# A change to a kernel

A Trainium2 kernel in raw Bass. Each change is traced through the code before it is run; then its result is given, and at the end why.

## The inputs

The reference program's inputs, by name, type and shape:

~~~text
L0_attn_a_x: float32 [16, 256, 128]
L0_attn_a_w_q: float32 [16, 64, 128]
L0_attn_a_w_k: float32 [16, 64, 128]
L0_attn_a_w_v: float32 [16, 64, 128]
L0_attn_a_w_o: float32 [128, 1024]
L0_attn_b_Wq: float32 [128, 1024]
L0_attn_b_Wk: float32 [128, 1024]
L0_attn_b_Wv: float32 [128, 1024]
L0_attn_b_Wpost: float32 [1024, 128]
L0_ffn_Wr: float32 [128, 16]
L0_ffn_Wg: float32 [16, 128, 64]
L0_ffn_Wu: float32 [16, 128, 64]
L0_ffn_Wd: float32 [16, 64, 128]
L0_ffn_Sg: float32 [128, 128]
L0_ffn_Su: float32 [128, 128]
L0_ffn_Sd: float32 [128, 128]
~~~

## The kernel

This version passes the check below. Parts that the changes do not touch are left out, as marked.

~~~python
from contextlib import ExitStack
import concourse.bass as bass
from concourse import mybir
F32 = mybir.dt.float32
F32R = mybir.dt.float32r
BF16 = mybir.dt.bfloat16
I32 = mybir.dt.int32
ALU = mybir.AluOpType
ACT = mybir.ActivationFunctionType
AX = mybir.AxisListType
P = 128
BATCH, SEQ = 16, 256
TILES = SEQ // P
HEADS, DH = 16, 64
PAIRS = HEADS // 2
EXPERTS = 16
EPS = 1e-5
SCALE = 1.0 / 8.0
NEG = -3.0e38
V_PARTS = 4
# ... lines 21 to 24 left out
FTOK = 512
FTILES = FTOK // P
FUNITS = BATCH * SEQ // FTOK
FPAIRS = EXPERTS // 2
FBLOCKS = FPAIRS + 1
DOWN_LAG = 4
HIGH_LAG = 2
# ... lines 32 to 35 left out
    def __init__(self, it, c, first=False, last=False, end=False):
        self.it, self.c, self.first, self.last, self.end = it, c, first, last, end
# ... lines 38 to 44 left out
def each_unit(eng, units, body):
    body(Unit(0, 0, first=True))
    with eng.Fori(0, (units - 2) // 2) as it:
        body(Unit(it, 1))
        body(Unit(it, 2))
    body(Unit((units - 2) // 2, 1, last=True))
# ... lines 51 to 74 left out
def build_program(nc, x_in, wq_a, wk_a, wv_a, wo_a, wq_b, wk_b, wv_b, wo_b, wr, wg, wu, wd, sg, su, sd, out):
    ctx = ExitStack()
    with ctx:
        def sb(name, shape, dt=F32):
            return ctx.enter_context(nc.sbuf_tensor(name, shape, dt))
        def sem(name):
            return ctx.enter_context(nc.semaphore(name))
# ... lines 82 to 87 left out
        m_hi = sb("m_hi", [P, HEADS, P], F32R)
        m_lo = sb("m_lo", [P, HEADS, P], F32R)
# ... lines 90 to 106 left out
        wide = sb("wide", [P, 4, HEADS * DH])
# ... lines 108 to 111 left out
        cat = sb("cat", [P, 2, PAIRS, SEQ])
# ... lines 113 to 118 left out
        xn = sb("xn", [P, FTILES, P])
        stats = sb("stats", [P, FTILES, 6])
        moments = sb("moments", [P, 3, FTILES])
        var = sb("var", [P, FTILES])
        newton = sb("newton", [P, 3, FTILES])
        prob_r = sb("prob_r", [P, 4, FTILES, EXPERTS])
        prob_w = sb("prob_w", [P, FTILES, EXPERTS + TOP8])
        rest_w = sb("rest_w", [P, FTILES, EXPERTS + TOP8])
        carrier = sb("carrier", [P, 1])
        top = sb("top", [P, 4, FTILES])
        top8 = sb("top8", [P, FTILES, TOP8])
        cw_parts = sb("cw_parts", [P, FTILES, P // EXPERTS, EXPERTS], BF16)
        cw_t = sb("cw_t", [3 * EXPERTS, 2, FTOK], BF16)
        values = wide[:, :, :].rearrange("p (s t) n -> p s t n", s=2)
        flat = wide[:, :, :].rearrange("p a n -> p (a n)")
# ... lines 134 to 137 left out
        hid_lo = cat_lo[:, :, :].rearrange("p a n -> p (a n)")[:, 0:3 * FTOK].rearrange("p (r n) -> p r n", r=3)
        banks = [ctx.enter_context(nc.psum_tensor(f"bank{i}", [P, 512], F32)) for i in range(8)]
        proj, score, turn, side = banks[0:2], banks[2:4], banks[4:6], banks[7]
        heads_out = banks[6]
        gate, up, spread, misc, acc = banks[0:2], banks[2:4], (banks[4], banks[7]), banks[5], banks[6]
        misc_b = misc[:, :].bitcast(BF16)
        loaded_x = sem("loaded_x")
        loaded_a = sem("loaded_a")
        loaded_b = sem("loaded_b")
        loaded_f = sem("loaded_f")
        stored = sem("stored")
        consts = sem("consts")
        prep_made = sem("prep_made")
        prep_hi = sem("prep_hi")
        prep_lo = sem("prep_lo")
        prep_turned = sem("prep_turned")
# ... lines 154 to 165 left out
        xn_done = sem("xn_done")
# ... lines 167 to 184 left out
        fxn_done = sem("fxn_done")
# ... lines 186 to 192 left out
        def side_use(layer, unit, event):
# ... lines 194 to 199 left out
            if unit.first:
                return start + NEXT_USES + pos
            return unit.count(SIDE_USES, start + 2 * NEXT_USES - SIDE_USES + pos)
        LAYER_USES = BATCH * SIDE_USES
        def before_layer(eng, layer):
            eng.wait_ge(side_free, LAYER_USES * (layer + 1))
        def turned(layer, k, q):
            at = (k * TILES + q - (0 if layer else k)) * P
            return slice(at, at + P)
        END = Unit(BATCH // 2, 0, end=True)
        FEND = Unit(FUNITS // 2, 0, end=True)
        FL = FUNITS * MISC_USES
        def misc_use(layer, unit, what):
            if unit is None:
                return FL * layer + ("x", "logits").index(what)
            if unit.end:
                return FL * (layer + 1) - 1
            order = ("cw", "out") if unit.last else ("cw", "x", "logits", "out")
            if unit.first:
                return FL * layer + 2 + order.index(what)
            return unit.count(MISC_USES, FL * layer + 1 + order.index(what))
        def weights_before(layer, unit, f):
            return unit.count(FPAIRS, FUNITS * FPAIRS * layer + (f if f >= 0 else f + 1))
# ... lines 223 to 228 stand in the diff
                q_rows, k_rows = raw_a[:, 0, :], raw_a[:, 1, :]
                for c in range(2):
                    jobs.append((("turn", [raw_a[:, 2, (4 * c + j) * P:(4 * c + j + 1) * P] for j in range(4)]), None, 1.0,
                                 v_hi[:, c * 512:(c + 1) * 512], v_lo[:, c * 512:(c + 1) * 512]))
                for c in range(2):
                    jobs.append((("turn", [raw_a[:, 3, (4 * c + j) * P:(4 * c + j + 1) * P] for j in range(4)]), None, 1.0,
# ... lines 235 to 241 stand in the diff
                for c in range(2):
# ... lines 243 to 254 stand in the diff
            for w, (hi, lo) in enumerate(((g_hi, g_lo), (u_hi, u_lo), (d_hi, d_lo))):
                for a, b in ((0, 4), (4, 8), (8, 9)):
                    jobs.append((None, raw_f[:, w, a:b, :].rearrange("p a n -> p (a n)"), 1.0,
                                 hi[:, a:b, :].rearrange("p a n -> p (a n)"), lo[:, a:b, :].rearrange("p a n -> p (a n)")))
# ... lines 259 to 264 stand in the diff
            made = MADE_START[stage]
            for i, (work, _, _, hi, _) in enumerate(JOBS[stage]):
                if work is None:
                    continue
                bank = banks[i % 4]
                if i >= 4 and JOBS[stage][i - 4][0] is not None:
                    eng.wait_ge(prep_lo, JOB_START[stage] + i - 3)
                for j, piece in enumerate(work[1]):
                    dst = bank[:, j * P:(j + 1) * P]
                    if work[0] == "turn":
                        last = eng.transpose(dst, piece, ident[:, :])
                    else:
                        last = eng.matmul(dst, piece[0], piece[1], start=True, stop=True)
                made += 1
                last.then_inc(prep_made, 1)
        def job_source(stage, i):
            work, src, _, hi, _ = JOBS[stage][i]
            if work is None:
                return src
# ... lines 284 to 298 stand in the diff
        def prepared(eng, stage):
            eng.wait_ge(prep_lo, JOB_START[stage] + len(JOBS[stage]))
        def turn_raw_pe(eng):
# ... lines 302 to 324 stand in the diff
            for w, part in enumerate((sg, su, sd)):
                eng.dma_start(raw_f[:, w, FPAIRS, :], part).then_inc(loaded_f, 16)
            eng.dma_start(raw_r[:, :], wr).then_inc(loaded_f, 16)
            for w, part in enumerate((wq_b, wk_b, wv_b)):
                eng.dma_start(raw_b[:, w, :], part).then_inc(loaded_b, 16)
            eng.dma_start(raw_b[:, 3, :].rearrange("p (j n) -> p j n", n=P), wo_b.rearrange("(j p) n -> p j n", p=P)).then_inc(loaded_b, 16)
            o_tiles = out.rearrange("b (t p) d -> p (b t) d", p=P)
            for w in range(FUNITS):
                done = FL + 2 + MISC_USES * (w + 1) + (3 if w < FUNITS - 2 else 1) if w < FUNITS - 1 else 2 * FL
                eng.wait_ge(misc_free, done)
                eng.dma_start(o_tiles[:, FTILES * w:FTILES * (w + 1), :], x[:, FTILES * w:FTILES * (w + 1), :]).then_inc(stored, 16)
            eng.wait_ge(stored, 16 * FUNITS)
        @block.gpsimd
        def _(eng):
# ... lines 339 to 351 left out
            for part in range(3):
                view = select[:, :, :].rearrange("p a (g f) -> p a g f", g=2)
                eng.affine_select(out=view, in_=view, compare_op=ALU.not_equal, fill=1.0, base=-EXPERTS * part,
                                  pattern=[[-2, FPAIRS], [-1, 2], [0, DH]], channel_multiplier=1).then_inc(consts, 1)
                eng.wait_ge(consts, 10 + part + 1)
            def scale(layer, unit, h):
# ... lines 358 to 362 left out
                else:
                    for t in range(TILES):
                        part = probs[:, h % 4, t, 0:(t + 1) * P]
                        last = eng.tensor_tensor(part, part, rec[:, h % 4, t:t + 1].to_broadcast([P, (t + 1) * P]), ALU.mult)
                last.then_inc(scaled, 1)
            def split(layer, unit, c, wait_out):
# ... lines 369 to 376 left out
                eng.tensor_tensor(cat_hi[:, c, :], cat[:, slot, c, :], zero[:, :].to_broadcast([P, SEQ]), ALU.subtract).then_inc(cat_hi_done, 1)
# ... lines 378 to 380 left out
            def pool_attention(layer):
                for h in range(S_AHEAD - 1):
                    scale(layer, Unit(0, 0), h)
                def unit_work(unit):
# ... lines 385 to 397 left out
            def pool_ffn(layer):
                def unit_work(unit):
# ... lines 400 to 411 left out
        def _(eng):
            eng.dma_start(raw_a[:, 2, :].rearrange("p (j d) -> p j d", d=P), wv_a.rearrange("(j g) v d -> (g v) j d", g=2)).then_inc(loaded_a, 16)
            eng.dma_start(raw_a[:, 3, :], wo_a).then_inc(loaded_a, 16)
            def take_x(layer, unit, slot):
                eng.wait_ge(side_made, side_use(layer, unit, ("x_t", 0)) + 1)
                eng.activation(xt_hi[:, slot, 0:SEQ], side[:, 0:SEQ], ACT.Copy).then_inc(xt_hi_done, 1)
# ... lines 418 to 421 left out
            def take_y(layer, unit, h):
                n = unit.count(HEADS, BATCH * HEADS * layer + h)
                eng.wait_ge(y_made, n + 1)
                eng.activation(y_hi[:, h % 2, :], proj[h % 2][:, 0:SEQ], ACT.Copy).then_inc(y_hi_done, 1)
            def exps(layer, unit, h):
                n = unit.count(HEADS, BATCH * HEADS * layer + h)
                eng.wait_ge(max_done, n + 1)
                for t in range(TILES):
# ... lines 430 to 433 left out
            def take_heads(layer, unit, p):
                eng.wait_ge(heads_made, unit.count(PAIRS, BATCH * PAIRS * layer + p) + 1)
                if p == 0:
                    wait(eng, cat_lo_done, unit.count(PAIRS, BATCH * PAIRS * layer - PAIRS))
                slot = unit.par if p >= 0 else 1 - unit.par
                eng.activation(cat[:, slot, p % PAIRS, :], heads_out[:, 0:SEQ], ACT.Copy).then_inc(heads_taken, 1)
            def gelu(unit):
                slot = 1 - unit.par
                eng.wait_ge(heads_taken, unit.count(PAIRS, BATCH * PAIRS))
                for half in range(2):
                    part = cat[:, slot, 4 * half:4 * half + 4, :]
                    eng.activation(part, part, ACT.Gelu).then_inc(gelu_done, 1)
            def take_out(layer, unit):
                eng.wait_ge(side_made, side_use(layer, unit, ("out", 0)) + 1)
                eng.activation(out_s[:, :], side[:, 0:SEQ], ACT.Copy).then_inc(side_free, 1)
# ... lines 449 to 454 stand in the diff
                    if e == "y":
                        take_y(layer, start, i)
                    elif e == "scores":
                        exps(layer, start, i)
                def unit_work(unit):
                    for h, step in enumerate(attention_stream(unit.first, unit.last)):
                        if ("out", O_PARTS - 1) in step:
                            take_out(layer, unit)
                        for i in range(V_PARTS):
# ... lines 464 to 470 left out
                            take_heads(layer, unit, h // 2 - 1)
                        if layer and not unit.first and h == 1:
# ... lines 473 to 483 stand in the diff
                    eng.activation(xt_hi[:, slot, :], misc[:, :], ACT.Copy).then_inc(fxt_hi_done, 1)
                def router(unit):
                    eng.wait_ge(misc_free, misc_use(layer, unit, "logits") + 1)
                    eng.activation(prob_r[:, 1, :, :], prob_r[:, 0, :, :], ACT.Exp).then_inc(router_exp, 1)
                def take_cw(unit, slot):
                    use_no = misc_use(layer, unit, "cw")
                    eng.wait_ge(misc_made, use_no + 1)
                    eng.activation(cw_t[:, slot, :], misc_b[0:3 * EXPERTS, 0:FTOK], ACT.Copy).then_inc(misc_free, 1)
                def silus(unit, f):
                    k = unit.count(FBLOCKS, FUNITS * FBLOCKS * layer + f)
# ... lines 494 to 497 left out
                def high(unit, f):
                    k = unit.count(FBLOCKS, FUNITS * FBLOCKS * layer + f)
                    slot = (unit.par * FBLOCKS + f) % 3
                    if f % FBLOCKS == FBLOCKS - 1:
                        eng.wait_ge(gated, k + 1)
                    else:
                        eng.wait_ge(weighted, weights_before(layer, unit, f) + 1)
                    wait(eng, down_made, k - 2)
                    eng.activation(hid_hi[:, slot, :], hid[:, slot, :], ACT.Copy).then_inc(hid_hi_done, 1)
# ... lines 507 to 514 stand in the diff
                            take_fout(unit)
                        silus(unit, f)
                        if f >= HIGH_LAG or not unit.first:
                            high(unit, f - HIGH_LAG)
                        if f == 0:
                            take_cw(unit, unit.par)
                        if f == 3 and not unit.last:
# ... lines 522 to 544 stand in the diff
                wait(eng, side_free, side_use(layer, unit, event))
            def three(dst, a_hi, a_lo, b_hi, b_lo, start=True, stop=True, masked=None):
                eng.matmul(dst, a_hi, b_hi, start=start, stop=False)
# ... lines 548 to 551 left out
            def attention(layer):
                def x_t(unit, number):
                    claim(layer, unit, ("x_t", 0))
                    eng.wait_ge(xn_done, number)
                    for t in range(TILES):
                        last = eng.transpose(side[:, t * P:(t + 1) * P], xn[:, t, :], ident[:, :])
                    last.then_inc(side_made, 1)
# ... lines 559 to 564 left out
                def y(unit, h):
                    n = unit.count(HEADS, BATCH * HEADS * layer + h)
                    slot = (unit.par + h // HEADS) % 2
# ... lines 568 to 593 left out
                def av(unit, p):
                    wait(eng, heads_taken, unit.count(PAIRS, BATCH * PAIRS * layer + p))
                    eng.wait_ge(turn_done, unit.count(HEADS, BATCH * HEADS * layer + 2 * p + 2))
                    slot = unit.par if p >= 0 else 1 - unit.par
                    for k in range(TILES):
                        q0 = 0 if layer else k * P
                        for g in range(2):
                            h = (2 * p + g) % HEADS
                            last = eng.matmul(heads_out[DH * g:DH * g + DH, q0:SEQ],
                                              values[:, slot, k, h * DH:(h + 1) * DH],
                                              probs_t[:, h % 4, turned(layer, k, q0 // P).start:turned(layer, k, TILES - 1).stop], start=(k == 0), stop=(k == TILES - 1),
# ... lines 605 to 616 left out
                def out_t(unit):
                    claim(layer, unit, ("out_t", 0))
                    for t in range(TILES):
                        last = eng.transpose(side[:, t * P:(t + 1) * P], out_s[:, t * P:(t + 1) * P], ident[:, :])
                    last.then_inc(side_made, 1)
                start = Unit(0, 0, first=True)
                for e, i in PROLOGUE:
                    if e == "x_t":
# ... lines 625 to 634 stand in the diff
                            if e == "probs_t":
                                probs_turned(unit, i)
                            elif e == "y":
# ... lines 638 to 642 left out
                            elif e == "out":
                                out(unit, i, unit.count(PAIRS, BATCH * PAIRS * layer - PAIRS))
                            elif e == "out_t":
                                out_t(unit)
                            elif e == "x_t":
                                x_t(unit, unit.count(1, BATCH * layer + 2))
                            else:
# ... lines 650 to 658 stand in the diff
                    wait(eng, misc_free, no)
                    eng.wait_ge(fxn_done, number)
                    for t in range(FTILES):
                        last = eng.transpose(misc[:, t * P:(t + 1) * P], xn[:, t, :], ident[:, :])
                    last.then_inc(misc_made, 1)
                def logits(unit, slot):
                    no = misc_use(layer, unit, "logits")
                    eng.wait_ge(misc_free, no)
                    for t in range(FTILES):
                        tok = slice(t * P, (t + 1) * P)
                        last = three(misc[:, t * EXPERTS:(t + 1) * EXPERTS], xt_hi[:, slot, tok], xt_lo[:, slot, tok],
                                     r_hi[:, :], r_lo[:, :])
                    last.then_inc(misc_made, 1)
                def cw_turned(unit, number):
# ... lines 673 to 675 left out
                    for t in range(FTILES):
# ... lines 677 to 693 left out
                def down(unit, f):
                    k = unit.count(FBLOCKS, FUNITS * FBLOCKS * layer + f)
                    slot = (unit.par * FBLOCKS + f) % 3
                    f %= FBLOCKS
                    if f == 0:
                        wait(eng, fout_done, unit.count(1, FUNITS * layer))
                    eng.wait_ge(hid_lo_done, k + 1)
                    three(acc[:, :], d_hi[:, f, :], d_lo[:, f, :], hid_hi[:, slot, :], hid_lo[:, slot, :],
                          start=(f == 0), stop=(f == FBLOCKS - 1)).then_inc(down_made, 1)
                def out_t(unit, number):
                    no = misc_use(layer, unit, "out")
                    eng.wait_ge(misc_free, no)
                    eng.wait_ge(fout_done, number)
# ... lines 707 to 714 stand in the diff
                        if f == 0:
                            cw_turned(unit, unit.count(1, FUNITS * layer + 1))
                        else:
                            spreads(unit, f - 1)
                        if f >= DOWN_LAG or not unit.first:
                            down(unit, f - DOWN_LAG)
                        if not unit.last:
                            if f == 2:
                                x_t(unit, unit.count(1, FUNITS * layer + 2))
                            if f == 4:
# ... lines 725 to 749 stand in the diff
                def __init__(self):
                    self.base, self.k = 0, 0
                def at(self, value):
                    self.base, self.k = value, 0
# ... lines 754 to 757 left out
            chain = Chain()
            def tiles_of(unit, ahead, tiles):
                if unit is None:
                    return x[:, 0:tiles, :]
                at = unit.count(tiles, ahead * tiles)
                return x[:, at:at + tiles, :] if isinstance(at, int) else x[:, bass.ds(at, tiles), :]
            NORM_PARTS = 5
            NORM = 16
            def normalise(src, tiles, part, done):
                mean, diff, both = (moments[:, i, 0:tiles] for i in range(3))
                v, r, a, b = var[:, 0:tiles], newton[:, 0, 0:tiles], newton[:, 1, 0:tiles], newton[:, 2, 0:tiles]
                if part == 0:
                    for t in range(tiles):
                        last = eng.bn_stats(stats[:, t, :], src[:, t, :])
                    chain.link(last)
                    even, odd = stats[:, 0:tiles, 1], stats[:, 0:tiles, 4]
                    eng.tensor_tensor(mean, even, odd, ALU.add)
                    eng.tensor_tensor(diff, even, odd, ALU.subtract)
                    chain.link(eng.tensor_tensor(both, stats[:, 0:tiles, 2], stats[:, 0:tiles, 5], ALU.add))
                    eng.tensor_scalar(mean, mean, 0.5, None, ALU.mult)
                    chain.link(eng.scalar_tensor_tensor(out=diff, in0=diff, scalar=0.25, in1=diff, op0=ALU.mult, op1=ALU.mult))
                    chain.link(eng.scalar_tensor_tensor(out=both, in0=both, scalar=1.0 / P, in1=diff, op0=ALU.mult, op1=ALU.add))
                if part == 1:
                    chain.link(eng.tensor_scalar(v, both, EPS, None, ALU.add))
                    chain.link(eng.tensor_scalar(a.bitcast(I32), v.bitcast(I32), 1, None, ALU.logical_shift_right))
                    chain.link(eng.tensor_scalar(r.bitcast(I32), a.bitcast(I32), -1.0, float(0x5F3759DF), ALU.mult, ALU.add))
                if part in (1, 2, 3):
                    chain.link(eng.scalar_tensor_tensor(out=a, in0=r, scalar=-0.5, in1=r, op0=ALU.mult, op1=ALU.mult))
                    chain.link(eng.tensor_tensor(b, a, v, ALU.mult))
                    chain.link(eng.scalar_tensor_tensor(out=r, in0=b, scalar=1.5, in1=r, op0=ALU.add, op1=ALU.mult))
                if part == 4:
                    for t in range(tiles):
                        last = eng.tensor_scalar(xn[:, t, :], src[:, t, :], mean[:, t:t + 1], r[:, t:t + 1],
                                                 ALU.subtract, ALU.mult)
                    last.then_inc(done, 1)
            def add_normalised(layer, unit, tiles, number):
                if layer:
                    eng.wait_ge(xn_done, number)
                    chain.link(eng.tensor_tensor(tiles, tiles, xn[:, 0:TILES, :], ALU.add))
# ... lines 797 to 809 left out
            def maxima(layer, unit, h):
                n = unit.count(HEADS, BATCH * HEADS * layer + h)
                eng.wait_ge(score_made, n + 1)
                if layer:
                    last = eng.tensor_reduce(negmax[:, h % 4, :], score[h % 2][:, :].rearrange("p (t k) -> p t k", t=TILES),
                                             AX.X, ALU.max, negate=True)
                else:
                    for t in range(TILES):
# ... lines 818 to 820 left out
            def reciprocals(layer, unit, h):
                eng.wait_ge(exp_done, unit.count(HEADS, BATCH * HEADS * layer + h) + 1)
                eng.reciprocal(rec[:, h % 4, :], sums[:, h % 4, :]).then_inc(rec_done, 1)
            def take_probs(layer, unit, h):
                n = unit.count(HEADS, BATCH * HEADS * layer + h)
                eng.wait_ge(turn_made, n + 1)
                cols = turned(layer, TILES - 1, TILES - 1).stop
                eng.tensor_copy(probs_t[:, h % 4, 0:cols], turn[h % 2][:, 0:cols]).then_inc(turn_done, 1)
            def add_out(layer, unit, tiles):
# ... lines 830 to 846 stand in the diff
                    elif e == "scores":
                        maxima(layer, start, i)
                        if i:
                            reciprocals(layer, start, i - 1)
                def unit_work(unit):
                    for h, step in enumerate(attention_stream(unit.first, unit.last)):
# ... lines 853 to 855 left out
                        if h + S_AHEAD - 1 < HEADS or not unit.last:
# ... lines 857 to 859 left out
                        if h == 0:
                            chain.at(unit.count(per, links + per))
                        if h < NORM_PARTS and not unit.last:
# ... lines 863 to 876 stand in the diff
                       .then_inc(misc_free, 1)
                def shift_logits(unit):
                    eng.wait_ge(misc_made, misc_use(layer, unit, "logits") + 1)
                    lg = misc[:, 0:FTILES * EXPERTS].rearrange("p (t e) -> p t e", e=EXPERTS)
                    chain.link(eng.tensor_reduce(top[:, 0, :], lg, AX.X, ALU.max))
                    eng.tensor_tensor(prob_r[:, 0, :, :], lg, wide_top(0), ALU.subtract).then_inc(misc_free, 1)
                def wide_top(i):
                    return top[:, i, :].unsqueeze(2).to_broadcast([P, FTILES, EXPERTS])
                e, kept = prob_r[:, 1, :, :], prob_r[:, 2, :, :]
                p, rest = prob_w[:, :, 0:EXPERTS], rest_w[:, :, 0:EXPERTS]
                def router_softmax(number):
                    eng.wait_ge(router_exp, number)
                    chain.link(eng.tensor_reduce(top[:, 0, :], e, AX.X, ALU.add))
                    chain.link(eng.reciprocal(top[:, 1, :], top[:, 0, :]))
                    chain.link(eng.tensor_tensor(p, e, wide_top(1), ALU.mult))
                def carry_wait():
                    eng.memset(carrier[:, :], 0.0)
                def router_pick():
                    carry_wait()
                    for t in range(FTILES):
                        last = eng.max(out=top8[:, t, :], in_=prob_w[:, t, 0:EXPERTS])
                    chain.link(last)
                    chain.link(eng.memset(top8[:, :, 2:TOP8], NONE))
                    carry_wait()
                    for t in range(FTILES):
                        last = eng.match_replace(out=rest_w[:, t, :], in_to_replace=top8[:, t, :],
                                                 in_values=prob_w[:, t, :], imm_value=0.0)
                    chain.link(last)
                def router_parts():
                    chain.link(eng.tensor_tensor(kept, p, rest, ALU.subtract))
                    parts = [cw_parts[:, :, i, :] for i in range(3)]
                    chain.link(eng.tensor_copy(parts[0], kept))
                    chain.link(eng.tensor_tensor(kept, kept, parts[0], ALU.subtract))
                    chain.link(eng.tensor_copy(parts[1], kept))
                    eng.tensor_tensor(parts[2], kept, parts[1], ALU.subtract).then_inc(cw_done, 1)
                def hidden(unit, f):
                    k = unit.count(FBLOCKS, FUNITS * FBLOCKS * layer + f)
# ... lines 914 to 919 left out
                def weigh(unit, f):
                    slot = (unit.par * FBLOCKS + f) % 3
                    eng.wait_ge(spread_made, weights_before(layer, unit, f) + 1)
                    eng.wait_ge(gated, unit.count(FBLOCKS, FUNITS * FBLOCKS * layer + f) + 1)
                    eng.tensor_tensor(hid[:, slot, :], spread[f % 2][:, :], hid[:, slot, :], ALU.mult).then_inc(weighted, 1)
                def add_fout(unit, tiles):
                    eng.wait_ge(misc_made, misc_use(layer, unit, "out") + 1)
# ... lines 927 to 954 stand in the diff
                            add_fout(unit, tiles_of(unit, -1, FTILES))
                        if f:
# ... lines 957 to 962 stand in the diff
                            shift_logits(unit)
                        if more and f == 6:
                            router_pick()
# ... lines 966 to 987 stand in the diff
def kernel(**inputs):
    import numpy as _np
# ... lines 990 to 994 left out
    for name in _INS:
        a = _np.ascontiguousarray(inputs[name])
        arrays[f"in_{name}"] = a
        args.append(nc.dram_tensor(f"in_{name}", a.shape, _mybir.dt.from_np(a.dtype), kind="ExternalInput").ap())
    y = nc.dram_tensor("out_x", (BATCH, SEQ, P), _mybir.dt.float32, kind="ExternalOutput").ap()
# ... lines 1000 to 1002 left out
~~~

## The check

Each version is built for the chip and then run in the instruction-level simulator with its race detector on. The run must end, and the outputs must be finite and agree with the reference within bounds. A version can fail by a data race, a semaphore race, a deadlock, NaN or inf, wrong values, a read of memory that it has not written, or a refusal by the build. The simulator fills memory that was never written with NaN and refuses most reads of bytes that still belong to an earlier tile.

## Change 1, to the kernel above

~~~diff
--- before.py
+++ after.py
@@ -223,6 +223,7 @@
         def before_ffn_end(eng, layer):
             eng.wait_ge(misc_free, FL * (layer + 1))
         raw_a = wide
+        raw_turned = cat[:, 0, :, :].rearrange("p a n -> p (a n)")
         def attention_jobs(layer):
             jobs = []
             if layer == 0:
@@ -235,7 +236,14 @@
                                  o_hi[:, 4 * c:4 * c + 4, :].rearrange("p a n -> p (a n)"),
                                  o_lo[:, 4 * c:4 * c + 4, :].rearrange("p a n -> p (a n)")))
             else:
-                q_rows, k_rows = wide[:, 0, :], wide[:, 1, :]
+                q_rows, k_rows = raw_turned[:, 0:HEADS * DH], raw_turned[:, HEADS * DH:2 * HEADS * DH]
+            for c in range(4):
+                heads = [8 * (c // 2) + 2 * j + c % 2 for j in range(4)]
+                pairs = [(q_rows[DH * (h % 2):DH * (h % 2) + DH, (h // 2) * P:(h // 2 + 1) * P],
+                          k_rows[DH * (h % 2):DH * (h % 2) + DH, (h // 2) * P:(h // 2 + 1) * P]) for h in heads]
+                jobs.append((("product", pairs), None, SCALE,
+                             m_hi[:, heads[0]:heads[-1] + 1:2, :], m_lo[:, heads[0]:heads[-1] + 1:2, :]))
+            if layer:
                 for c in range(2):
                     jobs.append((None, raw_b[:, 2, c * 512:(c + 1) * 512], 1.0,
                                  v_hi[:, c * 512:(c + 1) * 512], v_lo[:, c * 512:(c + 1) * 512]))
@@ -243,12 +251,6 @@
                     jobs.append((None, raw_b[:, 3, c * 512:(c + 1) * 512], 1.0,
                                  o_hi[:, 4 * c:4 * c + 4, :].rearrange("p a n -> p (a n)"),
                                  o_lo[:, 4 * c:4 * c + 4, :].rearrange("p a n -> p (a n)")))
-            for c in range(4):
-                heads = [8 * (c // 2) + 2 * j + c % 2 for j in range(4)]
-                pairs = [(q_rows[DH * (h % 2):DH * (h % 2) + DH, (h // 2) * P:(h // 2 + 1) * P],
-                          k_rows[DH * (h % 2):DH * (h % 2) + DH, (h // 2) * P:(h // 2 + 1) * P]) for h in heads]
-                jobs.append((("product", pairs), None, SCALE,
-                             m_hi[:, heads[0]:heads[-1] + 1:2, :], m_lo[:, heads[0]:heads[-1] + 1:2, :]))
             return jobs
         def ffn_jobs():
             jobs = []
@@ -259,6 +261,7 @@
             jobs.append((None, raw_r[:, :], 1.0, r_hi[:, :], r_lo[:, :]))
             return jobs
         JOBS = [attention_jobs(0), ffn_jobs(), attention_jobs(1)]
+        PRODUCTS = 4
         JOB_START = [0, len(JOBS[0]), len(JOBS[0]) + len(JOBS[1])]
         MADE_START = [0, len(JOBS[0]), len(JOBS[0])]
         def prep_pe(eng, stage):
@@ -284,15 +287,13 @@
             if work[0] == "product":
                 return banks[i % 4][:, :].rearrange("p (a n) -> p a n", a=4)
             return banks[i % 4][:, :]
-        def prep_act(eng, stage):
-            made = MADE_START[stage]
-            for i, (work, _, scale, hi, _) in enumerate(JOBS[stage]):
+        def prep_act(eng, stage, first=0, last=None):
+            for i, (work, _, scale, hi, _) in list(enumerate(JOBS[stage]))[first:last]:
                 if work is not None:
-                    made += 1
-                    eng.wait_ge(prep_made, made)
+                    eng.wait_ge(prep_made, MADE_START[stage] + i + 1)
                 eng.activation(hi, job_source(stage, i), ACT.Copy, scale=scale).then_inc(prep_hi, 1)
-        def prep_dve(eng, stage):
-            for i, (work, _, scale, hi, lo) in enumerate(JOBS[stage]):
+        def prep_dve(eng, stage, first=0, last=None):
+            for i, (work, _, scale, hi, lo) in list(enumerate(JOBS[stage]))[first:last]:
                 eng.wait_ge(prep_hi, JOB_START[stage] + i + 1)
                 eng.scalar_tensor_tensor(out=lo, in0=job_source(stage, i), scalar=scale, in1=hi.bitcast(F32),
                                          op0=ALU.mult, op1=ALU.subtract).then_inc(prep_lo, 1)
@@ -302,23 +303,21 @@
             eng.wait_ge(loaded_b, 4 * 16)
             for c in range(4):
                 for j in range(4):
-                    last = eng.transpose(banks[4 + c][:, j * P:(j + 1) * P],
+                    last = eng.transpose(banks[c][:, j * P:(j + 1) * P],
                                          raw_b[:, c // 2, ((c % 2) * 4 + j) * P:((c % 2) * 4 + j + 1) * P], ident[:, :])
                 last.then_inc(prep_turned, 1)
-            eng.wait_ge(prep_turned, 8)
         def turn_raw_act(eng):
-            eng.wait_ge(loaded_b, 4 * 16)
             for c in range(4):
                 eng.wait_ge(prep_turned, 4)
-                eng.activation(wide[:, c // 2, (c % 2) * 512:(c % 2 + 1) * 512], banks[4 + c][:, :], ACT.Copy)\
+                eng.activation(raw_turned[:, c * 512:(c + 1) * 512], banks[c][:, :], ACT.Copy)\
                    .then_inc(prep_turned, 1)
         @block.sync
         def _(eng):
             x_tiles = x_in.rearrange("b (t p) d -> p (b t) d", p=P)
+            eng.dma_start(x[:, 0:TILES, :], x_tiles[:, 0:TILES, :]).then_inc(loaded_x, 16)
             eng.dma_start(raw_a[:, 0, :].rearrange("p (j d) -> p j d", d=P), wq_a.rearrange("(j g) q d -> (g q) j d", g=2)).then_inc(loaded_a, 16)
             eng.dma_start(raw_a[:, 1, :].rearrange("p (j d) -> p j d", d=P), wk_a.rearrange("(j g) q d -> (g q) j d", g=2)).then_inc(loaded_a, 16)
-            eng.dma_start(x[:, 0:8, :], x_tiles[:, 0:8, :]).then_inc(loaded_x, 16)
-            eng.dma_start(x[:, 8:32, :], x_tiles[:, 8:32, :]).then_inc(loaded_x, 16)
+            eng.dma_start(x[:, TILES:, :], x_tiles[:, TILES:, :]).then_inc(loaded_x, 16)
             eng.dma_start(raw_f[:, 0, 0:FPAIRS, :].rearrange("p a (g f) -> p (a g) f", g=2), wg.rearrange("e d f -> d e f")).then_inc(loaded_f, 16)
             eng.dma_start(raw_f[:, 1, 0:FPAIRS, :].rearrange("p a (g f) -> p (a g) f", g=2), wu.rearrange("e d f -> d e f")).then_inc(loaded_f, 16)
             eng.dma_start(raw_f[:, 2, 0:FPAIRS, :], wd.rearrange("(a g) f d -> (g f) a d", g=2)).then_inc(loaded_f, 16)
@@ -449,6 +448,8 @@
             def act_attention(layer):
                 start = Unit(0, 0, first=True)
                 take_x(layer, None, 0)
+                if layer:
+                    act_ffn(0)[2]()
                 for i in range(0, V_PARTS, 2):
                     take_v(layer, None, i, 0)
                 for e, i in PROLOGUE:
@@ -473,11 +474,18 @@
                             gelu(unit)
                         if ("x_t", 0) in step:
                             take_x(layer, unit, 1 - unit.par)
+                        if not layer and unit.first and h < len(JOBS[1]):
+                            if h == 0:
+                                eng.wait_ge(loaded_f, 7 * 16)
+                            prep_act(eng, 1, h, h + 1)
                 each_unit(eng, BATCH, unit_work)
                 take_heads(layer, END, -1)
+                start_ffn, ffn_units, _ = act_ffn(layer)
                 if layer:
                     gelu(END)
+                start_ffn()
                 take_out(layer, END)
+                ffn_units()
             def act_ffn(layer):
                 def take_fx(unit, slot):
                     eng.wait_ge(misc_made, misc_use(layer, unit, "x") + 1)
@@ -507,8 +515,13 @@
                 def take_fout(unit):
                     eng.wait_ge(down_made, unit.count(FBLOCKS, FUNITS * FBLOCKS * layer))
                     eng.activation(fout_s, acc[:, :], ACT.Copy).then_inc(fout_done, 1)
-                take_fx(None, 0)
-                router(None)
+                def start_ffn():
+                    take_fx(None, 0)
+                    if not layer:
+                        turn_raw_act(eng)
+                    router(None)
+                    if not layer:
+                        prep_act(eng, 2, 0, PRODUCTS)
                 def unit_work(unit):
                     for f in range(FBLOCKS):
                         if f == DOWN_LAG and not unit.first:
@@ -522,23 +535,18 @@
                             take_fx(unit, 1 - unit.par)
                         if f == 4 and not unit.last:
                             router(unit)
-                each_unit(eng, FUNITS, unit_work)
-                for f in range(HIGH_LAG):
-                    high(FEND, f - HIGH_LAG)
-                take_fout(FEND)
+                        if not layer and unit.first and f < len(JOBS[2]) - PRODUCTS:
+                            prep_act(eng, 2, PRODUCTS + f, PRODUCTS + f + 1)
+                def ffn_units():
+                    each_unit(eng, FUNITS, unit_work)
+                    for f in range(HIGH_LAG):
+                        high(FEND, f - HIGH_LAG)
+                return start_ffn, ffn_units, lambda: take_fout(FEND)
             eng.wait_ge(loaded_a, 4 * 16)
             prep_act(eng, 0)
             act_attention(0)
-            before_layer(eng, 0)
-            eng.wait_ge(loaded_f, 7 * 16)
-            prep_act(eng, 1)
-            act_ffn(0)
-            before_ffn_end(eng, 0)
-            turn_raw_act(eng)
-            prep_act(eng, 2)
             act_attention(1)
-            before_layer(eng, 1)
-            act_ffn(1)
+            act_ffn(1)[2]()
         @block.tensor
         def _(eng):
             def claim(layer, unit, event):
@@ -625,10 +633,14 @@
                         x_t(None, BATCH * layer + 1)
                     elif e == "v":
                         v(None, i, 0)
+                        if layer and i == V_PARTS - 1:
+                            ffn(0)[2]()
                     elif e == "y":
                         y(start, i)
                     else:
                         scores(start, i)
+                if layer:
+                    before_ffn_end(eng, 0)
                 def unit_work(unit):
                     for step in attention_stream(unit.first, unit.last):
                         for e, i in step:
@@ -650,9 +662,15 @@
                                 v(unit, i, 1 - unit.par)
                 each_unit(eng, BATCH, unit_work)
                 av(END, -1)
+                start_ffn, ffn_units, _ = ffn(layer)
+                start_ffn()
                 for i in range(O_PARTS):
                     out(END, i, BATCH * PAIRS * (layer + 1) - PAIRS)
                 out_t(END)
+                before_layer(eng, layer)
+                if not layer:
+                    eng.wait_ge(prep_lo, JOB_START[2] + PRODUCTS)
+                ffn_units()
             def ffn(layer):
                 def x_t(unit, number):
                     no = misc_use(layer, unit, "x")
@@ -707,8 +725,15 @@
                     for t in range(FTILES):
                         last = eng.transpose(misc[:, t * P:(t + 1) * P], fout_s[:, t * P:(t + 1) * P], ident[:, :])
                     last.then_inc(misc_made, 1)
-                x_t(None, FUNITS * layer + 1)
-                logits(None, 0)
+                def start_ffn():
+                    prepared(eng, 1)
+                    x_t(None, FUNITS * layer + 1)
+                    if not layer:
+                        turn_raw_pe(eng)
+                    logits(None, 0)
+                    if not layer:
+                        eng.wait_ge(prep_turned, 8)
+                        prep_pe(eng, 2)
                 def unit_work(unit):
                     for f in range(FBLOCKS):
                         blocks(unit, f)
@@ -725,25 +750,19 @@
                                 logits(unit, 1 - unit.par)
                         if f == 7 and not unit.first:
                             out_t(unit, unit.count(1, FUNITS * layer))
-                each_unit(eng, FUNITS, unit_work)
-                for f in range(DOWN_LAG):
-                    down(FEND, f - DOWN_LAG)
-                out_t(FEND, FUNITS * (layer + 1))
+                def ffn_units():
+                    each_unit(eng, FUNITS, unit_work)
+                    for f in range(DOWN_LAG):
+                        down(FEND, f - DOWN_LAG)
+                return start_ffn, ffn_units, lambda: out_t(FEND, FUNITS * (layer + 1))
             eng.wait_ge(consts, 13)
             eng.wait_ge(loaded_a, 4 * 16)
             prep_pe(eng, 0)
             prepared(eng, 0)
             attention(0)
-            before_layer(eng, 0)
-            prepared(eng, 1)
-            ffn(0)
-            before_ffn_end(eng, 0)
-            turn_raw_pe(eng)
-            prep_pe(eng, 2)
             prepared(eng, 2)
             attention(1)
-            before_layer(eng, 1)
-            ffn(1)
+            ffn(1)[2]()
         @block.vector
         def _(eng):
             class Chain:
@@ -830,17 +849,14 @@
                 eng.wait_ge(side_made, side_use(layer, unit, ("out_t", 0)) + 1)
                 eng.tensor_tensor(tiles, tiles, side[:, 0:SEQ].rearrange("p (t d) -> p t d", t=TILES), ALU.add)\
                    .then_inc(side_free, 1)
-            def dve_attention(layer, links):
+            def dve_attention(layer):
                 start = Unit(0, 0, first=True)
-                chain.at(links)
-                for part in range(NORM_PARTS):
-                    normalise(tiles_of(None, 0, TILES), TILES, part, xn_done)
-                add_normalised(layer, None, tiles_of(None, 0, TILES), BATCH * layer + 1)
-                per = NORM + layer
-                assert chain.k == per
+                per, links = NORM + layer, ATTENTION_LINKS[layer]
                 low_x(layer, None, 0, BATCH * layer + 1)
                 for i in range(1, V_PARTS, 2):
                     take_v(layer, None, i, 0)
+                if layer:
+                    run_ffn(0)[2]()
                 for e, i in PROLOGUE:
                     if e == "y":
                         low_y(layer, start, i)
@@ -863,14 +879,20 @@
                             normalise(tiles_of(unit, 1, TILES), TILES, h, xn_done)
                         if h == NORM_PARTS - 1 and not unit.last:
                             add_normalised(layer, unit, tiles_of(unit, 1, TILES), unit.count(1, BATCH * layer + 2))
+                        if h < NORM_PARTS and unit.last:
+                            normalise(tiles_of(None, 0, FTILES), FTILES, h, fxn_done)
+                        if not layer and unit.first and h < len(JOBS[1]):
+                            prep_dve(eng, 1, h, h + 1)
                         if ("x_t", 0) in step:
                             low_x(layer, unit, 1 - unit.par, unit.count(1, BATCH * layer + 2))
                         if ("out_t", 0) in step:
                             add_out(layer, unit, tiles_of(unit, -1, TILES))
                 each_unit(eng, BATCH, unit_work)
+                start_ffn, ffn_units, _ = run_ffn(layer)
+                start_ffn()
                 add_out(layer, END, x[:, (BATCH - 1) * TILES:BATCH * TILES, :])
-                return links + per * BATCH
-            def dve_ffn(layer, links):
+                ffn_units()
+            def dve_ffn(layer):
                 def low_fx(unit, slot, number):
                     eng.wait_ge(fxt_hi_done, number)
                     eng.tensor_tensor(xt_lo[:, slot, :], misc[:, :], xt_hi[:, slot, :].bitcast(F32), ALU.subtract)\
@@ -927,28 +949,36 @@
                     eng.tensor_tensor(tiles, tiles, misc[:, :].rearrange("p (t d) -> p t d", t=FTILES), ALU.add)\
                        .then_inc(misc_free, 1)
                 return low_fx, shift_logits, router_softmax, router_pick, router_parts, hidden, weigh, add_fout
-            def run_ffn(layer, links):
-                low_fx, shift_logits, router_softmax, router_pick, router_parts, hidden, weigh, add_fout = dve_ffn(layer, links)
+            def run_ffn(layer):
+                low_fx, shift_logits, router_softmax, router_pick, router_parts, hidden, weigh, add_fout = dve_ffn(layer)
                 start = FUNITS * layer
-                PER = NORM + FROUTER
-                chain.at(links)
-                for part in range(NORM_PARTS):
-                    normalise(tiles_of(None, 0, FTILES), FTILES, part, fxn_done)
-                low_fx(None, 0, start + 1)
-                shift_logits(None)
-                router_softmax(start + 1)
-                router_pick()
-                router_parts()
-                assert chain.k == PER, chain.k
+                links = FFN_LINKS[layer]
+                def start_ffn():
+                    chain.at(links + NORM)
+                    low_fx(None, 0, start + 1)
+                    shift_logits(None)
+                    router_softmax(start + 1)
+                    if not layer:
+                        prep_dve(eng, 2, 0, PRODUCTS)
+                    router_pick()
+                    router_parts()
+                    assert chain.k == FROUTER, chain.k
                 def unit_work(unit):
                     for f in range(FBLOCKS):
                         hidden(unit, f)
                         more = not unit.last
                         if f == 0:
                             chain.at(unit.count(PER, links + PER))
+                        ahead = unit.last and not layer
+                        if not layer and unit.first and f < len(JOBS[2]) - PRODUCTS:
+                            prep_dve(eng, 2, PRODUCTS + f, PRODUCTS + f + 1)
                         for part in {0: (0, 1), 1: (2,), 2: (4,)}.get(f, ()):
                             if more:
                                 normalise(tiles_of(unit, 1, FTILES), FTILES, part, fxn_done)
+                            if ahead:
+                                normalise(tiles_of(None, 0, TILES), TILES, part, xn_done)
+                        if ahead and f == 2:
+                            add_normalised(1, None, tiles_of(None, 0, TILES), BATCH + 1)
                         if more and f == 6:
                             router_softmax(unit.count(1, start + 2))
                         if f == 8 and not unit.first:
@@ -957,6 +987,8 @@
                             weigh(unit, f - 1)
                         if more and f == 1:
                             normalise(tiles_of(unit, 1, FTILES), FTILES, 3, fxn_done)
+                        if ahead and f == 1:
+                            normalise(tiles_of(None, 0, TILES), TILES, 3, xn_done)
                         if more and f == 3:
                             low_fx(unit, 1 - unit.par, unit.count(1, start + 2))
                         if more and f == 4:
@@ -966,22 +998,22 @@
                         if more and f == 7:
                             router_parts()
                             assert chain.k == PER, chain.k
-                each_unit(eng, FUNITS, unit_work)
-                add_fout(FEND, x[:, (FUNITS - 1) * FTILES:FUNITS * FTILES, :])
-                return links + PER * FUNITS
+                return start_ffn, lambda: each_unit(eng, FUNITS, unit_work),\
+                    lambda: add_fout(FEND, x[:, (FUNITS - 1) * FTILES:FUNITS * FTILES, :])
             FROUTER = 1 + 3 + 3 + 4
+            PER = NORM + FROUTER
+            ATTENTION_LINKS = [0, NORM * BATCH + PER * FUNITS]
+            FFN_LINKS = [NORM * BATCH, ATTENTION_LINKS[1] + (NORM + 1) * BATCH]
+            eng.wait_ge(loaded_x, 16)
+            chain.at(0)
+            for part in range(NORM_PARTS):
+                normalise(tiles_of(None, 0, TILES), TILES, part, xn_done)
             eng.wait_ge(consts, 13)
             prep_dve(eng, 0)
             eng.wait_ge(loaded_x, 32)
-            links = dve_attention(0, 0)
-            before_layer(eng, 0)
-            prep_dve(eng, 1)
-            links = run_ffn(0, links)
-            before_ffn_end(eng, 0)
-            prep_dve(eng, 2)
-            links = dve_attention(1, links)
-            before_layer(eng, 1)
-            run_ffn(1, links)
+            dve_attention(0)
+            dve_attention(1)
+            run_ffn(1)[2]()
 _INS = ["L0_attn_a_x", "L0_attn_a_w_q", "L0_attn_a_w_k", "L0_attn_a_w_v", "L0_attn_a_w_o", "L0_attn_b_Wq", "L0_attn_b_Wk",
         "L0_attn_b_Wv", "L0_attn_b_Wpost", "L0_ffn_Wr", "L0_ffn_Wg", "L0_ffn_Wu", "L0_ffn_Wd", "L0_ffn_Sg", "L0_ffn_Su",
         "L0_ffn_Sd"]
~~~

### Trace

1. The hunks, in order.
   - `raw_turned` becomes a view of `cat[:, 0]`.
   - Stage 2 jobs now put the four products first.
   - `PRODUCTS = 4`. `prep_act` and `prep_dve` take job ranges, and `prep_made` is waited at `MADE_START + i + 1`.
   - `turn_raw_pe` and `turn_raw_act` use banks 0 to 3 instead of 4 to 7, and the wait for 8 moves out.
   - Sync splits x as 2 + 30 tiles instead of 8 + 24, with the small part first, both on `loaded_x`.
   - ACT, PE and DVE: the FFN is cut into start, units and tail. Stage 1 preparation moves into attention unit 0, stage 2 into FFN 0. The FFN tail moves into the attention 1 prologue.
   - DVE: normalisation for the next phase runs in the last unit, link bases become constants, and a new `wait_ge(loaded_x, 16)` stands first.

2. Job counts. `JOBS[0]` has 4 turns and 4 products = 8. `JOBS[1]` has 9 + 1 = 10, and `JOBS[2]` has 4 + 4 = 8. `JOB_START` = 0, 8, 18 and `MADE_START` = 0, 8, 8. The stage 2 products wait for `prep_made` 9, 10, 11, 12, and `prep_pe` gives exactly those. Jobs 4 to 7 have no PE work. Stage 1 covers h = 0..9 of 16 steps. Stage 2's remainder covers f = 0..3 of 9. No job is lost.

3. Are banks 0 to 3 free for `turn_raw_pe`? It follows `av(END, -1)`, which waits `turn_done` for all 256 heads. A turned head needs its exp, which read the score bank, and the scores needed y out of the proj bank. The last unit makes no values for a successor. The banks are idle.

4. `raw_turned` sits in `cat[:, 0]`. Attention's last unit is `Unit(7, 1)`, number 15, par 1. `take_heads(END, -1)` writes slot `1 - 0` = 1, so slot 0 belongs to unit 14. Its `out` parts run on PE inside unit 15 with base 8*15 - 8 = 112. The END call uses 120 for unit 15, so the bases agree. The waits inside `out` are in left-out lines. The products read heads from columns 0:1024 and 1024:2048, which c = 0,1 and c = 2,3 fill. The size is 8 * 256 = 2048, as needed.

5. `prep_turned`: four PE increments reach 4. ACT waits 4 before its first own increment, so only PE can satisfy that. PE's wait for 8 stands before `prep_pe(eng, 2)`, so the product matmuls neither read `raw_turned` early nor overwrite a bank still being copied. `eng.wait_ge(prep_lo, JOB_START[2] + PRODUCTS)` then frees the banks for gate and up.

6. Weights overwritten while in use? `m_hi` is rewritten after all y work of layer 0. `o_hi` is written from f = 0 of FFN unit 0, after `silus`, which needs PE blocks issued after `out(END, i, ...)`. PE matmuls complete in program order, so this closes. Whether the g, u and d buffers have aliases is in left-out lines.

7. Does the new start order deadlock? PE runs x_t, turns, logits, wait 8, products. ACT runs take_fx, turn copies, router, four copies. DVE runs low_fx, shift_logits, router_softmax, four lows. Logits need `low_fx`; the router needs `shift_logits`; softmax needs the router's exp; the lows need ACT's copies. Each edge points backwards, so there is no cycle.

8. Chain counts. Attention 0's last unit sets base 16*15 + 16 = 256 = `FFN_LINKS[0]`, and normalisation brings k to 16. `start_ffn` sets base 272, and 1 + 3 + 3 + 4 = 11 = `FROUTER`. FFN's last unit sets 256 + 27*8 = 472 = `ATTENTION_LINKS[1]`. Its parts (0,1), 2, 3, 4 give 16 links, plus one in `add_normalised`: 17 = `per`. Layer 1 ends at 472 + 17*16 = 744 = `FFN_LINKS[1]`.

9. `xn` rewritten early? In FFN's last unit, `x_t` for that unit ran in the previous one, and DVE's `low_fx` there waited for the ACT copy of its result. x tiles 0 and 1 received their FFN sum in unit 1. Both are safe.

10. FFN tail inside attention 1: `misc` is bank 5, also `turn[1]`. PE has `before_ffn_end(eng, 0)` before `unit_work`, so no turn starts while `add_fout` reads. Gate, up and spread banks were consumed before the matmuls of the last `down(FEND, ...)`. The place of `fout_s` relative to values slot 0 is in a left-out line and stays undecided.

11. Loads. Seven DMAs raise `loaded_f`: three large, three shared and `raw_r`. `7 * 16` is therefore the total. `loaded_b` at 64 and `loaded_a` at 64 are totals too.

12. Is `loaded_x` at 16 a total? Sync issues `x[:, 0:TILES, :]` with `.then_inc(loaded_x, 16)`, then two weight DMAs, then `x[:, TILES:, :]` with `.then_inc(loaded_x, 16)`. Sync waits for nothing between them. The final value is 32. The old DVE waited only for 32, where both must have landed. Now `eng.wait_ge(loaded_x, 16)` comes first, followed by `bn_stats` on tiles 0 and 1.

13. Can the second transfer supply part of that 16? The Trainium skill's page on DMA says each SDMA engine in use posts its own +1, and that two in-flight DMAs sharing a semaphore let a wait for the first's count pass before it has landed. With 128 partitions both use 16 engines, so 15 increments from the first and 1 from the second make 16. The same page denies FIFO completion per issuing engine, so issue order on sync does not close this. The two weight DMAs between them impose no wait either. The later `wait_ge(loaded_x, 32)` follows `normalise` and protects nothing before it.

14. Weighing. Counts, bank reuse and the new wait order close on printed lines, apart from the hidden aliases. The partial `loaded_x` wait is open on every build: increments of two unordered DMAs can meet it. It is also the first DVE wait, so it is met before any other suspect. The possible stale x read is its consequence. The forecast is a report of a semaphore race on `loaded_x`. The remaining doubt is whether the detector treats the two transfers of one queue as ordered.

Verdict before the run: it fails with a semaphore race (chance of passing: 21 in 100).

### Result

The version failed with a semaphore race.

~~~text
SemaphoreRace: DVE (I-8102) waits for semaphore $100 loaded_x >= 16, which can be met by SP (I-52) (incremented it to 16) and also by SP (I-55) (incremented it to 32): on hardware the wait may pass after either.
~~~

## Trying a fix

Step 13 already found this fault. DVE's I-8102 is the added `eng.wait_ge(loaded_x, 16)`; SP's I-52 and I-55 are the two unordered x loads, raising `loaded_x` ($100) to 16 and 32. The first load needs its own semaphore, which keeps both transfers in flight.

~~~diff
--- before.py
+++ after.py
@@ -143,4 +143,5 @@
         misc_b = misc[:, :].bitcast(BF16)
         loaded_x = sem("loaded_x")
+        loaded_first = sem("loaded_first")
         loaded_a = sem("loaded_a")
         loaded_b = sem("loaded_b")
@@ -315,5 +316,5 @@
         def _(eng):
             x_tiles = x_in.rearrange("b (t p) d -> p (b t) d", p=P)
-            eng.dma_start(x[:, 0:TILES, :], x_tiles[:, 0:TILES, :]).then_inc(loaded_x, 16)
+            eng.dma_start(x[:, 0:TILES, :], x_tiles[:, 0:TILES, :]).then_inc(loaded_first, 16)
             eng.dma_start(raw_a[:, 0, :].rearrange("p (j d) -> p j d", d=P), wq_a.rearrange("(j g) q d -> (g q) j d", g=2)).then_inc(loaded_a, 16)
             eng.dma_start(raw_a[:, 1, :].rearrange("p (j d) -> p j d", d=P), wk_a.rearrange("(j g) q d -> (g q) j d", g=2)).then_inc(loaded_a, 16)
@@ -1005,5 +1006,5 @@
             ATTENTION_LINKS = [0, NORM * BATCH + PER * FUNITS]
             FFN_LINKS = [NORM * BATCH, ATTENTION_LINKS[1] + (NORM + 1) * BATCH]
-            eng.wait_ge(loaded_x, 16)
+            eng.wait_ge(loaded_first, 16)
             chain.at(0)
             for part in range(NORM_PARTS):
@@ -1011,5 +1012,5 @@
             eng.wait_ge(consts, 13)
             prep_dve(eng, 0)
-            eng.wait_ge(loaded_x, 32)
+            eng.wait_ge(loaded_x, 16)
             dve_attention(0)
             dve_attention(1)
~~~

Each wait for 16 now asks for the whole total of a semaphore that one DMA raises, so no other transfer can supply part of it. The printed waits on `loaded_x` are both on DVE and both are adjusted. A left-out wait for 32 would deadlock, and one more semaphore is taken. The larger risk is a second fault behind this early one, such as the undecided place of `fout_s`; the printed counts otherwise close. Chance of passing: 82 in 100.

The patched version passed the check.

The patched version passed, so `loaded_first` cures the fault: each wait now asks for one transfer's whole total, and no left-out wait stood in the way. It gives up none of the change and adds no order between the transfers, at the price of one semaphore. A wait on sync before the second x load would have served too, by holding that load back. The patched version was not run on a chip.

## Why change 1 failed

The rule: a wait for part of a DMA semaphore's total is safe only if each increment it does not count is ordered after the wait, or after the increments that it counts. The Trainium skill's DMA page gives the mechanism. Before the change DVE's printed wait asked for 32, the total of both transfers. On a chip `bn_stats` could read tiles not yet fully landed; for this kernel that is not run.

The trace in hindsight. The forecast was right, and by the true cause. Steps 12 and 13 decided it. One detail of step 6 is false: the call `prep_act(eng, 2, PRODUCTS + f, PRODUCTS + f + 1)` writes `v_hi` at `f = 0` and `1` (jobs 4 and 5), and `o_hi` only at `f = 2` and `3` (jobs 6 and 7). The later write leaves its ordering argument standing. Recounted: jobs 8, 10, 8; starts 0, 8, 18; link bases 256, 472, 744; seven `loaded_f` DMAs. Step 3's "makes no values for a successor" rests on the left-out stream; steps 4, 6 and 10 mark their hidden lines. The failing result settles the doubt about the two transfers of one queue: the detector does not order their increments of `loaded_x`. The patched version keeps the bank, `cat` and tail moves, so the check found no fault in them there; on a chip they are not run.

To carry over. When a change makes an engine wait for part of a DMA semaphore's total, check that every DMA able to raise it either belongs to that count or is issued only after that wait's transfer is complete; otherwise give the early transfer its own semaphore, hold the later one back, or wait for the total.
